# Edge loop of a hand-synchronised GNN kernel: the row-redirect scratch split by unit parity in the row-numbering stage

A Trainium2 kernel in raw Bass, reviewed for correctness before it was run.

## The reference

~~~python
import numpy as np
import jax
import jax.numpy as jnp
def _softmax(x, axis=-1):
    return jax.nn.softmax(x, axis=axis)
def _gelu(x):
    return jax.nn.gelu(x, approximate=True)
def _silu(x):
    return jax.nn.silu(x)
def _sigmoid(x):
    return jax.nn.sigmoid(x)
def _layernorm(x, axis=-1, eps=1e-05):
    m = jnp.mean(x, axis=axis, keepdims=True)
    v = jnp.var(x, axis=axis, keepdims=True)
    return (x - m) / jnp.sqrt(v + eps)
def _scatter_add(tgt, idx, src, axis=0):
    return tgt.at[idx].add(src)
def _segment_sum(src, seg, n):
    return jax.ops.segment_sum(src, seg, n)
kernel_name = 'mk_gnn_preln_d1_gnn_r8_4bba0d'
def setup_inputs(seed: int=0):
    np.random.seed(seed)
    _w = jnp.asarray
    def _rec_inputs():
        import jax
        import jax.numpy as jnp
        _gk = jax.random.key(seed)
        x = -0.000202 + 1 * jax.random.normal(jax.random.fold_in(_gk, 1), (12500, 128), jnp.float32)
        src = jax.random.randint(jax.random.fold_in(_gk, 2), (400000,), 0, 12500, jnp.int32)
        dst = jnp.minimum((12500 * jax.random.uniform(jax.random.fold_in(_gk, 3), (400000,)) ** 2.0).astype(jnp.int32), 99999)
        _o = jnp.argsort(dst, stable=True)
        src = src[_o]
        dst = dst[_o]
        edge_attr_20 = jax.random.uniform(jax.random.fold_in(_gk, 12), (400000, 20), jnp.float32, 0.0, 1)
        edge_weight = jax.random.uniform(jax.random.fold_in(_gk, 13), (400000,), jnp.float32, 0.0, 0.999998)
        return (x, src, dst, edge_attr_20, edge_weight)
    x, src, dst, edge_attr_20, edge_weight = _rec_inputs()
    def _L0_gnn_setup():
        import jax, jax.numpy as jnp
        import numpy as np
        from jax.scipy.special import erf
        N_NODES = 6250
        N_EDGES = 100000
        N_BASIS = 128
        N_RBF = 20
        N_FILT = 128
        def smu(x, alpha=0.01, mu=2.5):
            return ((1 + alpha) * x + (1 - alpha) * x * erf(mu * (1 - alpha) * x)) / 2
        key = jax.random.key(seed)
        ks = jax.random.split(key, 16)
        x = jax.random.normal(ks[0], (N_NODES, N_BASIS), dtype=jnp.float32)
        f_ij = jax.random.uniform(ks[1], (N_EDGES, N_RBF), dtype=jnp.float32)
        rcut_ij = jax.random.uniform(ks[2], (N_EDGES,), dtype=jnp.float32)
        idx_i = jnp.sort(jax.random.randint(ks[3], (N_EDGES,), 0, N_NODES))
        idx_j = jax.random.randint(ks[4], (N_EDGES,), 0, N_NODES)
        s = lambda n: 1.0 / np.sqrt(n)
        W_in2f = jax.random.normal(ks[5], (N_FILT, N_BASIS), dtype=jnp.float32) * s(N_BASIS)
        W_f1 = jax.random.normal(ks[6], (N_FILT, N_RBF), dtype=jnp.float32) * s(N_RBF)
        b_f1 = jnp.zeros((N_FILT,), jnp.float32)
        W_f2 = jax.random.normal(ks[7], (N_FILT, N_FILT), dtype=jnp.float32) * s(N_FILT)
        b_f2 = jnp.zeros((N_FILT,), jnp.float32)
        W_o1 = jax.random.normal(ks[8], (N_BASIS, N_FILT), dtype=jnp.float32) * s(N_FILT)
        b_o1 = jnp.zeros((N_BASIS,), jnp.float32)
        W_o2 = jax.random.normal(ks[9], (N_BASIS, N_BASIS), dtype=jnp.float32) * s(N_BASIS)
        b_o2 = jnp.zeros((N_BASIS,), jnp.float32)
        return dict(x=x, f_ij=f_ij, rcut_ij=rcut_ij, idx_i=idx_i, idx_j=idx_j, W_in2f=W_in2f, W_f1=W_f1, b_f1=b_f1, W_f2=W_f2, b_f2=b_f2, W_o1=W_o1, b_o1=b_o1, W_o2=W_o2, b_o2=b_o2)
    _L0_gnn_all = _L0_gnn_setup()
    _L0_gnn_in = {k: v for k, v in _L0_gnn_all.items() if k in ('W_in2f', 'W_f1', 'b_f1', 'W_f2', 'b_f2', 'W_o1', 'b_o1', 'W_o2', 'b_o2')}
    del _L0_gnn_all
    return {'x': x, 'src': src, 'dst': dst, 'edge_attr_20': edge_attr_20, 'edge_weight': edge_weight, 'L0_gnn_W_in2f': _L0_gnn_in['W_in2f'], 'L0_gnn_W_f1': _L0_gnn_in['W_f1'], 'L0_gnn_b_f1': _L0_gnn_in['b_f1'], 'L0_gnn_W_f2': _L0_gnn_in['W_f2'], 'L0_gnn_b_f2': _L0_gnn_in['b_f2'], 'L0_gnn_W_o1': _L0_gnn_in['W_o1'], 'L0_gnn_b_o1': _L0_gnn_in['b_o1'], 'L0_gnn_W_o2': _L0_gnn_in['W_o2'], 'L0_gnn_b_o2': _L0_gnn_in['b_o2']}
def reference(x, src, dst, edge_attr_20, edge_weight, L0_gnn_W_in2f, L0_gnn_W_f1, L0_gnn_b_f1, L0_gnn_W_f2, L0_gnn_b_f2, L0_gnn_W_o1, L0_gnn_b_o1, L0_gnn_W_o2, L0_gnn_b_o2):
    import jax
    import jax.numpy as jnp
    def _L0_gnn_ref(x, f_ij, rcut_ij, idx_i, idx_j, W_in2f, W_f1, b_f1, W_f2, b_f2, W_o1, b_o1, W_o2, b_o2):
        import jax, jax.numpy as jnp
        import numpy as np
        from jax.scipy.special import erf
        N_NODES = 6250
        N_EDGES = 100000
        N_BASIS = 128
        N_RBF = 20
        N_FILT = 128
        def smu(x, alpha=0.01, mu=2.5):
            return ((1 + alpha) * x + (1 - alpha) * x * erf(mu * (1 - alpha) * x)) / 2
        h = x @ W_in2f.T
        Wij = smu(f_ij @ W_f1.T + b_f1) @ W_f2.T + b_f2
        Wij = Wij * rcut_ij[:, None]
        x_ij = h[idx_j] * Wij
        agg = jax.ops.segment_sum(x_ij, idx_i, num_segments=h.shape[0])
        out = smu(agg @ W_o1.T + b_o1) @ W_o2.T + b_o2
        return out
    h = jnp.maximum(_layernorm(x, axis=-1), 0.0)
    x = x + _L0_gnn_ref(h, edge_attr_20, edge_weight, src, dst, L0_gnn_W_in2f, L0_gnn_W_f1, L0_gnn_b_f1, L0_gnn_W_f2, L0_gnn_b_f2, L0_gnn_W_o1, L0_gnn_b_o1, L0_gnn_W_o2, L0_gnn_b_o2)
    return x
_drawn_inputs = setup_inputs
def setup_inputs(seed=0):
    import zlib
    import numpy as np
    out = dict(_drawn_inputs(seed))
    spreads = {'L0_gnn_b_f1': (0.0, 0.1),
     'L0_gnn_b_f2': (0.0, 0.1),
     'L0_gnn_b_o1': (0.0, 0.1),
     'L0_gnn_b_o2': (0.0, 0.1)}
    factors = {}
    for name, (base, spread) in spreads.items():
        noise = np.random.default_rng([zlib.crc32(name.encode()), seed]).standard_normal(out[name].shape)
        drawn = base * np.exp(spread * noise) if base else spread * noise
        out[name] = jnp.asarray(drawn.astype(out[name].dtype))
    for name, factor in factors.items():
        out[name] = (out[name] * factor).astype(out[name].dtype)
    return out
~~~

## The kernel before

This version failed with a data race:

~~~text
RaceCondition: Single-core race (core 0)
WRITE(redirect) without proper synchronization with prior op READ(redirect) which is DVE instruction #263, but this WRITE is only synchronized with DVE instructions through #262.
Prior Instruction I-931 : DVE TensorTensor wait:S[s_red]>=7 out=[dt.int32@row_idx_set:[[16, 128], [1, 4]]] in=[dt.float32@redirect_set:[[4, 128], [1, 4]], dt.float32@meta_p_set:[[48, 128], [1, 4]]] op=AluOpType.add  update:S[s_idx]++1
Current Instruction I-945 : DVE TensorScalarPtr wait:S[s_y]>=2 out=[dt.float32@redirect_set:[[4, 128], [1, 4]]] in=[dt.float32@p_tie1_set:[[512, 128], [1, 4]], dt.float32@tie_limit_set:[[1, 128], [1, 1]], dt.float32@meta_p_set+12:[[48, 128], [1, 4]]] op0=AluOpType.is_gt reverse0=False op1=AluOpType.mult reverse1=False apply_transpose=False is_tensor_scalar_addr=False is_scalar_tensor_tensor=True is_tensor_tensor_scan=False negate_second_output=False  update:S[s_red]++1
~~~

~~~python
import numpy as np
import concourse.bass as bass
from concourse import mybir
from contextlib import ExitStack
F32, BF16, I32 = mybir.dt.float32, mybir.dt.bfloat16, mybir.dt.int32
ALU = mybir.AluOpType
ACT = mybir.ActivationFunctionType
LANES = 128
TILES_U = 4
UNIT = LANES * TILES_U
UNITS_P = 2
PAIR = UNIT * UNITS_P
TILES_P = TILES_U * UNITS_P
BODY = 4
TABLES = TILES_P
NODE_P = 125
NODE_G = 4
SMU_S = 2.5 * 0.99 * 2 ** 0.5
SMU_W = 0.99 / SMU_S
SMU_L = 0.01 / SMU_W
EPS = 1e-5
class Count:
    def __init__(self, base, per_iter=0, i=None):
        self.base, self.per_iter, self.i = base, per_iter, i
    def value(self, times=1, plus=0):
        fixed = self.base * times + plus
        return fixed if self.i is None else self.i * (self.per_iter * times) + fixed
def wait_for(eng, sem, at, times=1, plus=0):
    v = at.value(times, plus)
    if at.i is None and v <= 0:
        return
    eng.wait_ge(sem, v)
def build(nc, n_nodes, n_edges, F, R, t):
    n_units = n_edges // UNIT
    n_pairs = n_units // UNITS_P
    n_tiles = n_edges // LANES
    n_iter = n_units // BODY
    node_tiles = n_nodes // NODE_P
    node_groups = node_tiles // NODE_G
    rows = n_nodes + LANES
    h_table = nc.dram_tensor("h_table", [n_nodes, F], F32, kind="Internal")
    tables = [nc.dram_tensor(f"sum_table{k}", [rows, F], F32, kind="Internal") for k in range(TABLES)]
    ctx = ExitStack()
    with ctx:
        def sb(name, shape, dt=F32):
            return ctx.enter_context(nc.sbuf_tensor(name, shape, dt))
        def ps(name, shape, dt=F32):
            return ctx.enter_context(nc.psum_tensor(name, shape, dt))
        def sem(name):
            return ctx.enter_context(nc.semaphore(name))
        ident = sb("ident", [LANES, LANES])
        ones_bf = sb("ones_bf", [LANES, LANES], BF16)
        zero_rows = sb("zero_rows", [LANES, 2 * F])
        tie_weight = sb("tie_weight", [LANES, 1])
        tie_limit = sb("tie_limit", [LANES, 1])
        lane = sb("lane", [LANES, 1])
        eps = sb("eps", [LANES, 1])
        w_in = sb("w_in", [F, F])
        w_f1 = sb("w_f1", [LANES, F])
        w_f2 = sb("w_f2", [F, F])
        w_o1 = sb("w_o1", [F, F])
        w_o2 = sb("w_o2", [F, F])
        b_o1 = sb("b_o1", [F, 1])
        b_o1s = sb("b_o1s", [F, 1])
        b_o2 = sb("b_o2", [LANES, F])
        b_f2 = sb("b_f2", [1, 3, F])
        b_f2_part = sb("b_f2_part", [1, 3, F], BF16)
        b_f2_rows = sb("b_f2_rows", [LANES, TILES_U, F], BF16)
        x_all = sb("x_all", [NODE_P, node_tiles, F])
        mean_var = sb("mean_var", [NODE_P, node_tiles, 2])
        stats = sb("stats", [NODE_P, node_tiles, 6])
        rstd = sb("rstd", [NODE_P, node_tiles])
        shift = sb("shift", [NODE_P, node_tiles])
        hn = sb("hn", [NODE_P, 2, NODE_G, F])
        hT = sb("hT", [F, 2, NODE_G, NODE_P])
        h_out = sb("h_out", [NODE_P, 2, NODE_G, F])
        src_i = sb("src_i", [LANES, n_tiles], I32)
        dst_i = sb("dst_i", [LANES, n_tiles + TILES_P], I32)
        META = 3
        meta = sb("meta", [LANES, META, n_tiles])
        meta_p = sb("meta_p", [LANES, 2, META, TILES_P])
        dst_p = sb("dst_p", [LANES, 2, TILES_P], I32)
        attr = sb("attr", [LANES, 2, PAIR])
        src_bc = sb("src_bc", [LANES, 2, PAIR], I32)
        hg = sb("hg", [LANES, 2, TILES_P, F])
        y_sb = sb("y_sb", [LANES, 2, TILES_P, F])
        row_idx = sb("row_idx", [LANES, 2, TILES_P], I32)
        gelu = sb("gelu", [F, 2, UNIT])
        act1 = sb("act1", [F, 2, UNIT])
        same = sb("same", [LANES, 2, TILES_U, LANES])
        msg = sb("msg", [LANES, 2, TILES_U, F])
        redirect = sb("redirect", [LANES, TILES_U])
        p_z = [ps(f"p_z{v}", [LANES, UNIT]) for v in range(2)]
        p_w = [ps(f"p_w{v}", [LANES, TILES_U, F]) for v in range(2)]
        p_y = [ps(f"p_y{v}", [LANES, TILES_U, F]) for v in range(2)]
        p_tie = [ps(f"p_tie{v}", [LANES, UNIT]) for v in range(2)]
        s_ld = sem("s_ld")
        s_meta = sem("s_meta")
        s_zero = sem("s_zero")
        s_pool = sem("s_pool")
        s_dve = sem("s_dve")
        s_bf2 = sem("s_bf2")
        s_act = sem("s_act")
        s_hn, s_hT, s_hTs, s_hm, s_ho = (sem(n) for n in ("s_hn", "s_hT", "s_hTs", "s_hm", "s_ho"))
        s_hst = [sem(f"s_hst{b}") for b in range(2)]
        s_a_done = sem("s_a_done")
        s_attr = [sem(f"s_attr{q}") for q in range(2)]
        s_srcbc = [sem(f"s_srcbc{q}") for q in range(2)]
        s_hg = [sem(f"s_hg{q}") for q in range(2)]
        s_scat = [sem(f"s_scat{k}") for k in range(TABLES)]
        s_z, s_gelu, s_smu, s_w, s_msg, s_same, s_y, s_ysb, s_idx, s_rot = (
            sem(n) for n in ("s_z", "s_gelu", "s_smu", "s_w", "s_msg", "s_same", "s_y", "s_ysb", "s_idx", "s_rot"))
        s_go = sem("s_go")
        s_dst = sem("s_dst")
        s_metap = sem("s_metap")
        s_red = sem("s_red")
        s_tab = [sem(f"s_tab{b}") for b in range(2)]
        s_ot = [sem(f"s_ot{b}") for b in range(2)]
        s_sum, s_aT, s_aTs, s_u, s_oe, s_os, s_om, s_of, s_ub, s_acc = (
            sem(n) for n in ("s_sum", "s_aT", "s_aTs", "s_u", "s_oe", "s_os", "s_om", "s_of", "s_ub", "s_acc"))
        N_LD = 10
        x_view = t["x"].rearrange("(p n) f -> p n f", p=NODE_P)
        h_view = h_table[:, :].rearrange("(p n) f -> p n f", p=NODE_P)
        out_view = t["out"].rearrange("(p n) f -> p n f", p=NODE_P)
        tab_view = [tb[0:n_nodes, :].rearrange("(p n) f -> p n f", p=NODE_P) for tb in tables]
        tab_in = [hg, y_sb]
        block = ctx.enter_context(nc.Block())
        @block.sync
        def _(sp):
            sp.dma_start(x_all[:, :, :], x_view).then_inc(s_ld, 16)
            for dst, src in ((w_in[:, :], t["w_inT"]), (w_f2[:, :], t["w_f2T"]),
                             (w_o1[:, :], t["w_o1T"]), (w_o2[:, :], t["w_o2T"]),
                             (b_o1[:, :], t["b_o1"]), (b_f2[0:1, 0, :], t["b_f2"]),
                             (b_o2[:, :], t["b_o2"].partition_broadcast(LANES))):
                sp.dma_start(dst, src).then_inc(s_ld, 16)
            sp.wait_ge(s_pool, 1)
            sp.dma_start(w_f1[0:R, :], t["w_f1T"]).then_inc(s_ld, 16)
            sp.dma_start(w_f1[R:R + 1, :], t["b_f1"]).then_inc(s_ld, 16)
            sp.dma_start(src_i[:, :], t["src_col"]).then_inc(s_meta, 16)
            sp.dma_start(dst_i[:, 0:n_tiles], t["dst_col"]).then_inc(s_meta, 16)
            sp.dma_start(meta[:, 2, :], t["weight_col"]).then_inc(s_meta, 16)
            sp.wait_ge(s_dve, 3)
            for part in range(3):
                for k in range(TILES_U):
                    sp.dma_start(b_f2_rows[part:part + 1, k, :], b_f2_part[0:1, part, :]).then_inc(s_bf2, 16)
            with sp.Fori(0, node_groups) as g:
                sp.wait_ge(s_ho, g + 1)
                sp.dma_start(h_view[:, bass.ds(g * NODE_G, NODE_G), :],
                             h_out[:, 0, :, :]).then_inc(s_hst[0], 16)
                sp.wait_ge(s_hst[0], (g + 1) * 16)
                sp.sem_inc(s_a_done, 1)
            def load_pair(p, q):
                wait_for(sp, s_z, p, 2, -2)
                sp.dma_start(attr[0:R, q, :], t["attrT"][:, bass.ds(p.value() * PAIR, PAIR)]).then_inc(s_attr[q], 16)
                wait_for(sp, s_same, p, 2, -2)
                sp.dma_start(src_bc[:, q, :],
                             t["src"][:, bass.ds(p.value() * PAIR, PAIR)].partition_broadcast(LANES)).then_inc(s_srcbc[q], 16)
            sp.wait_ge(s_pool, 2)
            for q in range(2):
                load_pair(Count(q), q)
            with sp.Fori(1, n_iter) as i:
                for q in range(2):
                    load_pair(Count(q, 2, i), q)
            with sp.Fori(0, node_groups) as g:
                sp.wait_ge(s_of, g + 1)
                sp.dma_start(out_view[:, bass.ds(g * NODE_G, NODE_G), :], h_out[:, 0, :, :]).then_inc(s_ot[0], 16)
                sp.wait_ge(s_ot[0], (g + 1) * 16)
                sp.sem_inc(s_acc, 1)
        @block.gpsimd
        def _(pool):
            pool.memset(w_f1[:, :], 0.0).then_inc(s_pool, 1)
            pool.memset(attr[:, :, :], 1.0).then_inc(s_pool, 1)
            pool.memset(zero_rows[:, :], 0.0)
            pool.memset(ones_bf[:, :], 1.0)
            pool.memset(eps[:, :], EPS)
            pool.memset(b_f2_rows[:, :, :], 0.0)
            pool.iota(lane[:, :], pattern=[[0, 1]], base=0, channel_multiplier=1,
                      allow_small_or_imprecise_dtypes=True)
            pool.memset(dst_i[:, n_tiles:], 0)
            pool.memset(ident[:, :], 0.0).then_inc(s_pool, 1)
            pool.wait_ge(s_pool, 3)
            pool.affine_select(out=ident[:, :], in_=ident[:, :], compare_op=ALU.not_equal, fill=1.0, base=0,
                               pattern=[[-1, LANES]], channel_multiplier=1).then_inc(s_pool, 1)
            pool.wait_ge(s_pool, 4)
            for k, tb in enumerate(tables):
                whole = rows // (2 * LANES)
                flat = tb[0:whole * 2 * LANES, :].rearrange("(n p two) f -> p n (two f)", p=LANES, two=2)
                pool.dma_start(flat, zero_rows[:, :].unsqueeze(1).to_broadcast([LANES, whole, 2 * F])).then_inc(s_zero, 16)
                left = rows - whole * 2 * LANES
                if left:
                    pool.dma_start(tb[whole * 2 * LANES:rows, :], zero_rows[0:left, 0:F]).then_inc(s_zero, 16)
            pool.wait_ge(s_zero, 16 * TABLES * (2 if rows % (2 * LANES) else 1))
            pool.wait_ge(s_a_done, node_groups)
            def gather(p, q):
                wait_for(pool, s_dst, p, 1, 1)
                pool.sem_inc(s_go, 1)
                for k in range(TILES_P):
                    pool.indirect_dma_start(out=hg[:, q, k, :], out_offset=None, in_=h_table[:, :],
                                            in_offset=bass.IndirectOffsetOnAxis(ap=dst_p[:, q, k:k + 1], axis=0),
                                            ).then_inc(s_hg[q], 16)
            def scatter(p, q):
                for v in range(UNITS_P):
                    wait_for(pool, s_idx, p, 2, v + 1)
                    wait_for(pool, s_ysb, p, 2, v + 1)
                    for k in range(v * TILES_U, (v + 1) * TILES_U):
                        wait_for(pool, s_scat[k], p, 16)
                    pool.sem_inc(s_rot, 1)
                    for k in range(v * TILES_U, (v + 1) * TILES_U):
                        pool.indirect_dma_start(out=tables[k][:, :],
                                                out_offset=bass.IndirectOffsetOnAxis(ap=row_idx[:, q, k:k + 1], axis=0),
                                                in_=y_sb[:, q, k, :], in_offset=None,
                                                compute_op=ALU.add).then_inc(s_scat[k], 16)
            gather(Count(0), 0)
            gather(Count(1), 1)
            scatter(Count(0), 0)
            with pool.Fori(1, n_iter) as i:
                gather(Count(0, 2, i), 0)
                scatter(Count(-1, 2, i), 1)
                gather(Count(1, 2, i), 1)
                scatter(Count(0, 2, i), 0)
            scatter(Count(n_pairs - 1), 1)
            for k in range(TABLES):
                pool.wait_ge(s_scat[k], 16 * n_pairs)
            with pool.Fori(0, node_groups) as g:
                pool.wait_ge(s_sum, g)
                for k in range(TABLES):
                    pool.dma_start(tab_in[k // 4][0:NODE_P, (k // 2) % 2, (k % 2) * 4:(k % 2) * 4 + 4, :],
                                   tab_view[k][:, bass.ds(g * NODE_G, NODE_G), :]).then_inc(s_tab[0], 16)
        @block.scalar
        def _(act):
            act.wait_ge(s_dve, 4)
            act.wait_ge(s_pool, 4)
            act.activation(rstd[:, :], mean_var[:, :, 1], ACT.Sqrt, bias=eps[0:NODE_P, :]).then_inc(s_act, 1)
            act.wait_ge(s_dve, 6)
            with act.Fori(0, node_groups) as g:
                act.wait_ge(s_hT, g)
                for k in range(NODE_G):
                    last = act.activation(hn[:, 0, k, :], x_all[:, bass.ds(g * NODE_G + k, 1), :].rearrange("p a f -> p (a f)"),
                                          ACT.Relu, bias=shift[:, bass.ds(g * NODE_G + k, 1)],
                                          scale=rstd[:, bass.ds(g * NODE_G + k, 1)])
                last.then_inc(s_hn, 1)
                act.wait_ge(s_hm, g + 1)
                act.wait_ge(s_a_done, g)
                act.copy(h_out[:, 0, :, :], p_w[0][0:NODE_P, :, :]).then_inc(s_ho, 1)
            def gelu_of(n, v):
                wait_for(act, s_z, n, 1, 1)
                wait_for(act, s_smu, n, 1, -1)
                act.activation(gelu[:, v, :], p_z[v][:, :], ACT.Gelu, scale=SMU_S).then_inc(s_gelu, 1)
            def rows_out(n, q, v):
                wait_for(act, s_y, n, 1, 1)
                wait_for(act, s_rot, n, 1, -1)
                act.copy(y_sb[:, q, v * TILES_U:(v + 1) * TILES_U, :], p_y[v][:, :, :]).then_inc(s_ysb, 1)
            def step(n, c, do_gelu=True):
                if do_gelu:
                    gelu_of(n, c % 2)
                if n.i is not None or n.base >= 2:
                    rows_out(Count(n.base - 2, n.per_iter, n.i), ((c - 2) // 2) % 2, c % 2)
            for c in range(BODY):
                step(Count(c), c)
            with act.Fori(1, n_iter) as i:
                for c in range(BODY):
                    step(Count(c, BODY, i), c)
            for c in range(2):
                step(Count(n_units + c), c, do_gelu=False)
            with act.Fori(0, node_groups) as g:
                act.wait_ge(s_u, g + 1)
                act.activation(gelu[:, 0, 0:NODE_G * NODE_P], p_z[1][:, 0:NODE_G * NODE_P], ACT.Gelu,
                               scale=SMU_S, bias=b_o1s[:, :]).then_inc(s_oe, 1)
        @block.vector
        def _(dve):
            dve.wait_ge(s_ld, 16 * N_LD)
            dve.wait_ge(s_pool, 4)
            dve.tensor_copy(b_f2_part[0:1, 0, :], b_f2[0:1, 0, :]).then_inc(s_dve, 1)
            dve.wait_ge(s_dve, 1)
            dve.tensor_tensor(b_f2[0:1, 1, :], b_f2[0:1, 0, :], b_f2_part[0:1, 0, :], ALU.subtract).then_inc(s_red, 1)
            dve.wait_ge(s_red, 1)
            dve.tensor_copy(b_f2_part[0:1, 1, :], b_f2[0:1, 1, :]).then_inc(s_dve, 1)
            dve.wait_ge(s_dve, 2)
            dve.tensor_tensor(b_f2[0:1, 2, :], b_f2[0:1, 1, :], b_f2_part[0:1, 1, :], ALU.subtract).then_inc(s_red, 1)
            dve.wait_ge(s_red, 2)
            dve.tensor_copy(b_f2_part[0:1, 2, :], b_f2[0:1, 2, :]).then_inc(s_dve, 1)
            for n in range(node_tiles):
                last = dve.bn_stats(stats[:, n, :], x_all[:, n, :])
            last.then_inc(s_red, 1)
            dve.wait_ge(s_red, 3)
            for n in range(node_tiles):
                last = dve.bn_aggr(mean_var[:, n, :], stats[:, n, :])
            last.then_inc(s_dve, 1)
            dve.wait_ge(s_act, 1)
            dve.reciprocal(rstd[:, :], rstd[:, :]).then_inc(s_dve, 1)
            dve.wait_ge(s_dve, 5)
            dve.scalar_tensor_tensor(shift[:, :], mean_var[:, :, 0], -1.0, rstd[:, :], ALU.mult, ALU.mult).then_inc(s_dve, 1)
            dve.tensor_scalar(w_f2[:, :], w_f2[:, :], SMU_W, None, ALU.mult)
            dve.tensor_scalar(w_o2[:, :], w_o2[:, :], SMU_W, None, ALU.mult)
            dve.tensor_scalar(b_o1s[:, :], b_o1[:, :], SMU_S, None, ALU.mult)
            dve.tensor_scalar(tie_limit[:, :].bitcast(I32), lane[:, :], -1.0, 190.0, ALU.mult, ALU.add).then_inc(s_red, 1)
            dve.wait_ge(s_red, 4)
            dve.tensor_scalar(tie_weight[:, :].bitcast(I32), tie_limit[:, :].bitcast(I32), 23, None,
                              ALU.logical_shift_left).then_inc(s_red, 1)
            dve.wait_ge(s_red, 5)
            dve.tensor_scalar(tie_limit[:, :], tie_weight[:, :], 2.5, None, ALU.mult)
            dve.tensor_scalar(lane[:, :], lane[:, :], float(n_nodes), None, ALU.add).then_inc(s_red, 1)
            dve.wait_ge(s_red, 6)
            dve.wait_ge(s_meta, 48)
            dve.tensor_copy(meta[:, 0, :], src_i[:, :])
            dve.tensor_scalar(meta[:, 1, :], src_i[:, :], -1.0, lane[:, :], ALU.mult, ALU.add).then_inc(s_dve, 1)
            dve.wait_ge(s_dve, 7)
            with dve.Fori(0, node_groups) as g:
                dve.wait_ge(s_hT, g + 1)
                dve.wait_ge(s_hm, g)
                dve.tensor_copy(hT[:, 0, :, :], p_y[0][:, :, 0:NODE_P]).then_inc(s_hTs, 1)
            dve.wait_ge(s_ho, node_groups)
            dve.tensor_tensor(x_all[:, :, :], x_all[:, :, :],
                              b_o2[0:NODE_P, :].unsqueeze(1).to_broadcast([NODE_P, node_tiles, F]), ALU.add)
            def pair_meta(p, q):
                dve.tensor_copy(meta_p[:, q, :, :], meta[:, :, bass.ds(p.value() * TILES_P, TILES_P)]).then_inc(s_metap, 1)
                wait_for(dve, s_metap, p, 1, 1)
            def pair_dst(p, q):
                dve.tensor_copy(dst_p[:, q, :], dst_i[:, bass.ds(p.value() * TILES_P, TILES_P)]).then_inc(s_dst, 1)
            def same_source(n, p, q, v):
                cols = slice(v * TILES_U, (v + 1) * TILES_U)
                if v == 0:
                    wait_for(dve, s_srcbc[q], Count(p.base // 2, p.per_iter // 2, p.i), 16, 16)
                wait_for(dve, s_y, n, 1, -1)
                dve.tensor_tensor(same[:, v, :, :],
                                  src_bc[:, q, v * UNIT:(v + 1) * UNIT].rearrange("p (k e) -> p k e", k=TILES_U),
                                  meta_p[:, q, 0, cols].unsqueeze(2).to_broadcast([LANES, TILES_U, LANES]),
                                  ALU.is_equal).then_inc(s_same, 1)
            def smu(n, v):
                wait_for(dve, s_gelu, n, 1, 1)
                wait_for(dve, s_w, n, 1, -1)
                dve.scalar_tensor_tensor(act1[:, v, :], p_z[v][:, :], SMU_L, gelu[:, v, :], ALU.mult, ALU.add).then_inc(s_smu, 1)
            def message(n, p, q, v):
                wait_for(dve, s_w, n, 1, 1)
                if v == 0:
                    wait_for(dve, s_hg[q], Count(p.base // 2, p.per_iter // 2, p.i), 16 * TILES_P, 16 * TILES_P)
                wait_for(dve, s_y, n, 1, -1)
                for k in range(TILES_U):
                    kk = v * TILES_U + k
                    last = dve.scalar_tensor_tensor(msg[:, v, k, :], p_w[v][:, k, :], meta_p[:, q, 2, kk:kk + 1],
                                                    hg[:, q, kk, :], ALU.mult, ALU.mult)
                last.then_inc(s_msg, 1)
            def row_numbers(n, q, v):
                cols = slice(v * TILES_U, (v + 1) * TILES_U)
                wait_for(dve, s_y, n, 1, 1)
                wait_for(dve, s_rot, n, 1, -1)
                dve.scalar_tensor_tensor(redirect[:, :], p_tie[v][:, 0:TILES_U], tie_limit[:, :], meta_p[:, q, 1, cols],
                                         ALU.is_gt, ALU.mult).then_inc(s_red, 1)
                wait_for(dve, s_red, n, 1, 7)
                dve.tensor_tensor(row_idx[:, q, cols], redirect[:, :], meta_p[:, q, 0, cols], ALU.add).then_inc(s_idx, 1)
            def step(i, c, base, new=True):
                def unit(back):
                    return Count(base + c - back, BODY if i is not None else 0, i)
                def pair(back):
                    return Count((base + c - back) // 2, 2 if i is not None else 0, i)
                q0, q1, q2 = ((c - b) // 2 % 2 for b in range(3))
                v0, v1, v2 = ((c - b) % 2 for b in range(3))
                if new and c % 2 == 0:
                    pair_meta(pair(0), q0)
                if new:
                    same_source(unit(0), pair(0), q0, v0)
                    smu(unit(0), v0)
                if i is not None or 1 <= base + c <= n_units:
                    message(unit(1), pair(1), q1, v1)
                if new and c % 2 == 0 and not (i is None and base + c + 2 >= n_units):
                    pair_dst(pair(-2), (q0 + 1) % 2)
                if i is not None or base + c >= 2:
                    row_numbers(unit(2), q2, v2)
            dve.tensor_copy(dst_p[:, 0, :], dst_i[:, 0:TILES_P]).then_inc(s_dst, 1)
            for c in range(BODY):
                step(None, c, 0)
            with dve.Fori(1, n_iter) as i:
                for c in range(BODY):
                    step(i, c, 0)
            for c in range(2):
                step(None, c, n_units, new=False)
            acc = msg[0:NODE_P, 0, :, :]
            act1n = act1[:, 0, 0:NODE_G * NODE_P]
            zb = act1[:, 1, 0:NODE_G * NODE_P]
            with dve.Fori(0, node_groups) as g:
                dve.wait_ge(s_tab[0], (g + 1) * (16 * TABLES))
                dve.wait_ge(s_aT, g)
                for k in range(1, TABLES):
                    prev = tab_in[0][0:NODE_P, 0, 0:4, :] if k == 1 else acc
                    ins = dve.tensor_tensor(acc, prev, tab_in[k // 4][0:NODE_P, (k // 2) % 2, (k % 2) * 4:(k % 2) * 4 + 4, :], ALU.add)
                    ins.then_inc(s_ub, 1)
                    dve.wait_ge(s_ub, g * (TABLES - 1) + k)
                dve.sem_inc(s_sum, 1)
                dve.wait_ge(s_aT, g + 1)
                dve.wait_ge(s_u, g)
                dve.tensor_copy(hT[:, 0, :, :], p_y[0][:, :, 0:NODE_P]).then_inc(s_aTs, 1)
                dve.wait_ge(s_oe, g + 1)
                dve.tensor_scalar(zb, p_z[1][:, 0:NODE_G * NODE_P], b_o1[:, :], None, ALU.add).then_inc(s_red, 1)
                dve.wait_ge(s_red, g + (6 + n_units + 1))
                dve.wait_ge(s_om, g)
                dve.scalar_tensor_tensor(act1n, zb, SMU_L, gelu[:, 0, 0:NODE_G * NODE_P], ALU.mult, ALU.add).then_inc(s_os, 1)
                dve.wait_ge(s_om, g + 1)
                dve.wait_ge(s_acc, g)
                dve.tensor_tensor(h_out[:, 0, :, :], p_w[0][0:NODE_P, :, :], x_all[:, bass.ds(g * NODE_G, NODE_G), :],
                                  ALU.add).then_inc(s_of, 1)
        @block.tensor
        def _(pe):
            pe.wait_ge(s_ld, 16 * N_LD)
            pe.wait_ge(s_pool, 4)
            with pe.Fori(0, node_groups) as g:
                pe.wait_ge(s_hn, g + 1)
                pe.wait_ge(s_hTs, g)
                for k in range(NODE_G):
                    last = pe.transpose(p_y[0][:, k, 0:NODE_P], hn[:, 0, k, :], ident[0:NODE_P, 0:NODE_P])
                last.then_inc(s_hT, 1)
                pe.wait_ge(s_hTs, g + 1)
                pe.wait_ge(s_ho, g)
                for k in range(NODE_G):
                    last = pe.matmul(p_w[0][0:NODE_P, k, :], hT[:, 0, k, :], w_in[:, :], start=True, stop=True)
                last.then_inc(s_hm, 1)
            pe.wait_ge(s_hTs, node_groups)
            pe.wait_ge(s_ho, node_groups)
            pe.wait_ge(s_dve, 7)
            pe.wait_ge(s_bf2, 16 * 3 * TILES_U)
            def filter1(n, p, q, v):
                if v == 0:
                    wait_for(pe, s_attr[q], Count(p.base // 2, p.per_iter // 2, p.i), 16, 16)
                wait_for(pe, s_smu, n, 1, -1)
                pe.matmul(p_z[v][:, :], w_f1[:, :], attr[:, q, v * UNIT:(v + 1) * UNIT], start=True, stop=True).then_inc(s_z, 1)
            def filter2(n, v):
                wait_for(pe, s_smu, n, 1, 1)
                wait_for(pe, s_msg, n, 1, -1)
                pe.matmul(p_w[v][:, :, :], ones_bf[:, :], b_f2_rows[:, :, :], start=True, stop=False)
                for k in range(TILES_U):
                    last = pe.matmul(p_w[v][:, k, :], act1[:, v, k * LANES:(k + 1) * LANES], w_f2[:, :],
                                     start=False, stop=(k == TILES_U - 1))
                last.then_inc(s_w, 1)
            def sum_same(n, v):
                wait_for(pe, s_msg, n, 1, 1)
                wait_for(pe, s_same, n, 1, 1)
                wait_for(pe, s_idx, n, 1, -1)
                wait_for(pe, s_ysb, n, 1, -1)
                for k in range(TILES_U):
                    pe.matmul(p_tie[v][:, k:k + 1], same[:, v, k, :], tie_weight[:, :], start=True, stop=True)
                    last = pe.matmul(p_y[v][:, k, :], same[:, v, k, :], msg[:, v, k, :], start=True, stop=True)
                last.then_inc(s_y, 1)
            def step(i, c, base, new=True):
                def unit(back):
                    return Count(base + c - back, BODY if i is not None else 0, i)
                if new:
                    filter1(unit(0), Count((base + c) // 2, 2 if i is not None else 0, i), c // 2 % 2, c % 2)
                if i is not None or 1 <= base + c <= n_units:
                    filter2(unit(1), (c - 1) % 2)
                if i is not None or base + c >= 2:
                    sum_same(unit(2), c % 2)
            for c in range(BODY):
                step(None, c, 0)
            with pe.Fori(1, n_iter) as i:
                for c in range(BODY):
                    step(i, c, 0)
            for c in range(2):
                step(None, c, n_units, new=False)
            pe.wait_ge(s_ysb, n_units)
            with pe.Fori(0, node_groups) as g:
                pe.wait_ge(s_sum, g + 1)
                pe.wait_ge(s_aTs, g)
                for k in range(NODE_G):
                    last = pe.transpose(p_y[0][:, k, 0:NODE_P], msg[0:NODE_P, 0, k, :], ident[0:NODE_P, 0:NODE_P])
                last.then_inc(s_aT, 1)
                pe.wait_ge(s_aTs, g + 1)
                pe.wait_ge(s_os, g)
                pe.matmul(p_z[1][:, 0:NODE_G * NODE_P], w_o1[:, :], hT[:, 0, :, :], start=True, stop=True).then_inc(s_u, 1)
                pe.wait_ge(s_os, g + 1)
                pe.wait_ge(s_of, g)
                for k in range(NODE_G):
                    last = pe.matmul(p_w[0][0:NODE_P, k, :], act1[:, 0, k * NODE_P:(k + 1) * NODE_P], w_o2[:, :],
                                     start=True, stop=True)
                last.then_inc(s_om, 1)
def kernel(**inputs):
    import concourse.bacc as bacc
    from concourse.bass_utils import run_bass_kernel_spmd as run
    x = np.asarray(inputs["x"])
    n_nodes, F = x.shape
    attr = np.asarray(inputs["edge_attr_20"])
    n_edges, R = attr.shape
    padded = -(-n_edges // (BODY * UNIT)) * (BODY * UNIT)
    def pad(a):
        out = np.zeros((padded,) + a.shape[1:], a.dtype)
        out[:n_edges] = a
        return out
    def col(a):
        return np.ascontiguousarray(pad(np.asarray(a)).reshape(-1, LANES).T)
    g = {k[len("L0_gnn_"):]: np.asarray(v) for k, v in inputs.items() if k.startswith("L0_gnn_")}
    arrays = {
        "x": np.ascontiguousarray(x),
        "attrT": np.ascontiguousarray(pad(attr).T),
        "src": pad(np.asarray(inputs["src"])).reshape(1, -1),
        "src_col": col(inputs["src"]),
        "dst_col": col(inputs["dst"]),
        "weight_col": col(inputs["edge_weight"]),
        "w_inT": np.ascontiguousarray(g["W_in2f"].T),
        "w_f1T": np.ascontiguousarray(g["W_f1"].T),
        "w_f2T": np.ascontiguousarray(g["W_f2"].T),
        "w_o1T": np.ascontiguousarray(g["W_o1"].T),
        "w_o2T": np.ascontiguousarray(g["W_o2"].T),
        "b_f1": g["b_f1"].reshape(1, F),
        "b_f2": g["b_f2"].reshape(1, F),
        "b_o1": g["b_o1"].reshape(F, 1),
        "b_o2": g["b_o2"].reshape(1, F),
    }
    nc = bacc.Bacc("TRN2", target_bir_lowering=False, num_devices=1)
    t = {k: nc.dram_tensor(f"in_{k}", a.shape, mybir.dt.from_np(a.dtype), kind="ExternalInput").ap()
         for k, a in arrays.items()}
    t["out"] = nc.dram_tensor("out", (n_nodes, F), F32, kind="ExternalOutput").ap()
    build(nc, n_nodes, padded, F, R, t)
    r = run(nc, [{f"in_{k}": a for k, a in arrays.items()}], core_ids=[0])
    return r.results[0]["out"]
~~~

## The change

The kernel runs a pre-norm graph convolution with explicit semaphores. Each 512-edge unit merges edges that share a source within a 128-edge tile, then sends duplicates to spare rows before an accumulating scatter. The change gives the redirect scratch two halves, chosen by unit parity `v`, so that a unit no longer overwrites the values the preceding unit's row-number add is reading. Reuse of a half two units later is ordered by the existing `s_y`/`s_idx` chain through TensorE.

~~~diff
--- before.py
+++ after.py
@@ -88,9 +88,9 @@
         gelu = sb("gelu", [F, 2, UNIT])
         act1 = sb("act1", [F, 2, UNIT])
         same = sb("same", [LANES, 2, TILES_U, LANES])
         msg = sb("msg", [LANES, 2, TILES_U, F])
-        redirect = sb("redirect", [LANES, TILES_U])
+        redirect = sb("redirect", [LANES, 2, TILES_U])
         p_z = [ps(f"p_z{v}", [LANES, UNIT]) for v in range(2)]
         p_w = [ps(f"p_w{v}", [LANES, TILES_U, F]) for v in range(2)]
         p_y = [ps(f"p_y{v}", [LANES, TILES_U, F]) for v in range(2)]
         p_tie = [ps(f"p_tie{v}", [LANES, UNIT]) for v in range(2)]
@@ -343,12 +343,12 @@
             def row_numbers(n, q, v):
                 cols = slice(v * TILES_U, (v + 1) * TILES_U)
                 wait_for(dve, s_y, n, 1, 1)
                 wait_for(dve, s_rot, n, 1, -1)
-                dve.scalar_tensor_tensor(redirect[:, :], p_tie[v][:, 0:TILES_U], tie_limit[:, :], meta_p[:, q, 1, cols],
+                dve.scalar_tensor_tensor(redirect[:, v, :], p_tie[v][:, 0:TILES_U], tie_limit[:, :], meta_p[:, q, 1, cols],
                                          ALU.is_gt, ALU.mult).then_inc(s_red, 1)
                 wait_for(dve, s_red, n, 1, 7)
-                dve.tensor_tensor(row_idx[:, q, cols], redirect[:, :], meta_p[:, q, 0, cols], ALU.add).then_inc(s_idx, 1)
+                dve.tensor_tensor(row_idx[:, q, cols], redirect[:, v, :], meta_p[:, q, 0, cols], ALU.add).then_inc(s_idx, 1)
             def step(i, c, base, new=True):
                 def unit(back):
                     return Count(base + c - back, BODY if i is not None else 0, i)
                 def pair(back):
~~~

## The check

The check is the build for the chip, then a run in the instruction-level simulator with its race detector on. The run must end, and the outputs must be finite and agree with the reference within bounds. The ways it can end:

A. it passes
B. a data race: two accesses to the same memory (SBUF, PSUM or DRAM) that nothing orders, a PSUM bank conflict among them
C. a semaphore race: a wait that different increments can meet, or an increment or clear that is not ordered with a wait and can change what the wait sees
D. deadlock or hang: instructions wait on each other for ever, whether the build finds the cycle, the simulator stops, or the run times out
E. NaN or inf turns up in an output or on the way
F. wrong values: finite, but they differ from the reference by more than the check allows
G. a read of memory that was never written or still holds another tile's data, or an access out of bounds
H. the build refuses the kernel: no space, an operand or instruction that the hardware rules do not allow, or a check of the builder such as low-precision accumulation
I. the chip stops the program with an error

## The review, before the run

N is the unit a DVE step starts. The step runs `pair_meta` (even N), `same_source(N)`, `smu(N)`, `message(N-1)`, `pair_dst` (even N) and `row_numbers(N-2)`. The earlier report sets the rule: a DVE write after a DVE read needs a wait or an explicit drain that covers the read, even with several DVE instructions between them. The Trainium skill's page "VectorE: DVE Perf Modes" likewise says the pipeline drain is no data fence between DVE instructions.

**redirect.** `row_numbers(n)` writes `redirect[:, v, :]`, last read by `row_numbers(n-2)`.
- DVE waits for `s_y >= n+1`. PE's `sum_same(n)` first waits for `s_idx >= n-1`, which the add of unit n-2 raises, so reuse is ordered.
- The read after the write is held by `wait_for(dve, s_red, n, 1, 7)`. Exactly six `s_red` increments precede the loop, so unit 0 needs 7. Safe.

**row_idx and y_sb.** `s_rot >= n-1` means the pool passed its `s_scat` waits for unit n-2, so the scatters of unit n-4 have landed. Safe.

**hg and dst_p.** `pair_dst` follows the message that last reads the `hg` half. That half's eight gathers were awaited through `s_hg[q]`, 128 per pair. Safe.

**same, act1, msg, gelu.** `s_y >= N-1`, `s_w >= N-1`, `s_y >= N-2` and `s_smu >= n-1` each cover the reader two units back. Safe.

**PSUM.** The tensors fill eight banks. `p_z` is refilled after `s_smu >= n-1`, `p_w` after `s_msg >= n-1`, and `p_y`/`p_tie` after both `s_idx` and `s_ysb`. ACT and DVE reads of `p_z` are ordered by `s_gelu`. Safe.

**meta_p.** This deserves the least trust. `pair_meta(p, q)` issues `dve.tensor_copy(meta_p[:, q, :, :], ...)` with no wait in front; its `s_metap` wait comes after the write and protects only the new readers. The half last held pair p-2.

The last reader of pair p-2 is `row_numbers(2p-3)`, at step N = 2p-1. Its final instruction is the add reading `meta_p[:, q, 0, cols]`. The next DVE data instruction, at step 2p, is `pair_meta(p)`.

- Prologue step c=3 runs `row_numbers(1)` with q2 = 0, v2 = 1, reading `meta_p[:, 0, 0, 4:8]`. The first loop trip then opens with `pair_meta(2)`, q0 = 0, which overwrites that half.
- Even if loop entry ordered those two, the body repeats the pattern. At i=1, c=1, `row_numbers(3)` has q2 = (-1)//2 % 2 = 1. At c=2, `pair_meta(3)` has q0 = 1.

The last DVE wait before this write is `s_red >= n+7`, which covers the `redirect` write but not the add after it. The add raises `s_idx`, which DVE never waits on; only PE and the pool do, and nothing they raise is awaited by DVE in that gap. This is the same read-then-write pattern on one engine as in the earlier report, now on `meta_p`. Splitting `redirect` does not affect it.

**Counts and deadlock.** Padding gives 784 units, 392 pairs and `n_iter` = 196. The largest semaphore is `s_hg` at 25088. Every wait looks back to work already issued in an earlier or the same step, and no cycle was found. The tail's `s_red` wait of `g + 6 + 784 + 1` matches.

**Space and indices.** SBUF use is about 184 KiB per partition, under the limit; the change adds 16 bytes. Scatter rows stay below n_nodes+128, and the spare rows are distinct per lane.

**Numerics.** An earlier duplicate gives a tie of at least 3 weights, above the 2.5 limit. Later duplicates alone give less than 2. Padded edges have weight 0.

**Tail.** `acc`, `zb`, `hT` and `h_out` are ordered by `s_ub`, `s_om`, `s_aT`, `s_u` and `s_acc`. No fault found.

Chances: A 3%, B 93%, C 1%, D 1%, E 0.3%, F 0.7%, G 0.4%, H 0.4%, I 0.2%.
Forecast: B

## The result

The version failed with a data race.

~~~text
RaceCondition: Single-core race (core 0)
WRITE(meta_p) without proper synchronization with prior op READ(meta_p) which is DVE instruction #271, but this WRITE is only synchronized with DVE instructions through #270.
Prior Instruction I-947 : DVE TensorTensor wait:S[s_red]>=8 out=[dt.int32@row_idx_set+4:[[16, 128], [1, 4]]] in=[dt.float32@redirect_set+4:[[8, 128], [1, 4]], dt.float32@meta_p_set+4:[[48, 128], [1, 4]]] op=AluOpType.add  update:S[s_idx]++1
Current Instruction I-953 : DVE TensorCopy out=[dt.float32@meta_p_set:[[48, 128], [1, 24]]] in=[dt.float32@meta_set:R[DVE_tmp_960][[9408, 128], [3136, 3], [1, 8]]]  update:S[s_metap]++1
~~~

## The repair

A later version passed the same check. Against the failing version:

~~~diff
--- before.py
+++ after.py
@@ -313,6 +313,7 @@
             dve.tensor_tensor(x_all[:, :, :], x_all[:, :, :],
                               b_o2[0:NODE_P, :].unsqueeze(1).to_broadcast([NODE_P, node_tiles, F]), ALU.add)
             def pair_meta(p, q):
+                wait_for(dve, s_idx, p, 2, -2)
                 dve.tensor_copy(meta_p[:, q, :, :], meta[:, :, bass.ds(p.value() * TILES_P, TILES_P)]).then_inc(s_metap, 1)
                 wait_for(dve, s_metap, p, 1, 1)
             def pair_dst(p, q):
~~~

## Why

The fault is in `pair_meta`. Its copy `dve.tensor_copy(meta_p[:, q, :, :], ...)` has no wait in front of it. The wait that follows, `wait_for(dve, s_metap, p, 1, 1)`, orders only the readers of the new values. Nothing orders the copy after the last reader of the values it replaces.

`meta_p` has two halves, so pair p overwrites what pair p-2 left. A DVE step for unit N ends with `row_numbers(N-2)`. The last reader of pair p-2 is therefore `row_numbers(2p-3)`, at the end of step 2p-1. Its final instruction is the add `dve.tensor_tensor(row_idx[:, q, cols], redirect[:, v, :], meta_p[:, q, 0, cols], ALU.add)`. Step 2p then opens with `pair_meta(p)`, so the two data instructions are neighbours in DVE order.

The report matches p = 2.
- The prior instruction waits for `S[s_red]>=8`. `wait_for(dve, s_red, n, 1, 7)` gives 8 for n = 1, so it is the add of unit 1, at prologue step c = 3. The offset in `meta_p_set+4` is half 0, row 0, columns 4 to 7.
- The current instruction writes 24 elements from the start of `meta_p_set`. That is the whole of half 0 (3 × 8). Its source address is in a register, so it is inside the loop. Of the two steps that call `pair_meta`, c = 0 and c = 2, only c = 0 has q0 = 0, and the first trip, i = 1, comes straight after the prologue: this is `pair_meta(2)`.

The last DVE wait before the copy is the add's own `s_red` wait, which covers the `redirect` write just before the add. That is why the tool says the copy is synchronised through #270 while the read is #271. The add raises `s_idx`, but in this version no DVE instruction waits on `s_idx`. The indirect route through PE lags too far: `row_numbers(1)` waits for `s_y >= 2`, and `sum_same(1)` asks only for `s_idx >= 0`.

The repair adds one line before the copy: `wait_for(dve, s_idx, p, 2, -2)`. Only `row_numbers` raises `s_idx`, once per unit. The value 2p-2 is reached when the add of unit 2p-3 completes, which is the last reader. For p = 2 the wait is for 2. In the loop it is 4i-2 at c = 0 and 4i at c = 2. For pairs 0 and 1 the values are -2 and 0, and `wait_for` emits nothing, which is right because neither half has yet been used. The other readers of pair p-2, in `same_source`, `message` and `row_numbers`, come earlier in DVE order. The wait cannot block for ever, because DVE has already issued every add it counts.

This is a cure: it waits for the completion of the reader itself. The diff holds only this line, and the later version passed, so the line is sufficient for this check.

The earlier split of `redirect` has nothing to do with this race, but it did remove the reported one. The write in `row_numbers(1)` that failed before was passed, and the split stays in the version that passes. The new wait alone would not replace it, because step 3 has no `pair_meta` between the adds of units 0 and 1 (not run).

## On a chip

Not settled by anything shown. The VectorE page of the Trainium skill measures stale reads when one Vector instruction reads what the preceding one wrote, with no semaphore between; it measures no case of a write overtaking an earlier instruction's read, and the PSUM page calls the VectorE queue strict FIFO. If the copy did overtake the add, the code shows that source numbers of the wrong pair would enter `row_idx`, and the scatter would add rows in the wrong places.

## The review in hindsight

The review named the letter, the buffer and the pair of instructions. The deciding step was to ask of `pair_meta` who last read the half being overwritten. It found `row_numbers(2p-3)`, then noted that "The last DVE wait before this write is `s_red >= n+7`, which covers the `redirect` write but not the add after it." The example it counted out, `row_numbers(1)` reading `meta_p[:, 0, 0, 4:8]` before `pair_meta(2)`, is the one the tool reported. It hedged on whether loop entry might order those two and supplied a second case inside the body; the report shows that loop entry did not order them. No real flaw shows in the steps that led to the forecast.

## What to carry to other kernels

When a data race is fixed by splitting one scratch buffer, look at the other operands of the instruction that was reading it: the add here also read `meta_p`, whose reuse was just as unordered. For each rotating buffer, name the last reader of the old contents and find what orders the overwrite after it, such as a wait, before the overwrite, on an increment raised by this reader, or by an instruction that is itself ordered after this reader's completion. In both reports shown here, program order between DVE instructions did not count as that wait. A wait placed after a write protects the new readers and says nothing about the old ones.
